# The mid phase's branch join on VectorE, with its partial sum staged in PSUM for the first half of the steps

A Trainium2 kernel in raw Bass, reviewed for correctness before it was run.

## The reference

~~~python
import numpy as np
import jax
import jax.numpy as jnp
def _softmax(x, axis=-1):
    return jax.nn.softmax(x, axis=axis)
def _gelu(x):
    return jax.nn.gelu(x, approximate=True)
def _silu(x):
    return jax.nn.silu(x)
def _sigmoid(x):
    return jax.nn.sigmoid(x)
def _layernorm(x, axis=-1, eps=1e-5):
    m = jnp.mean(x, axis=axis, keepdims=True)
    v = jnp.var(x, axis=axis, keepdims=True)
    return (x - m) / jnp.sqrt(v + eps)
def _scatter_add(tgt, idx, src, axis=0):
    return tgt.at[idx].add(src)
def _segment_sum(src, seg, n):
    return jax.ops.segment_sum(src, seg, n)
kernel_name = 'mk_conv_attn_hybrid_d2_conv_nchw256_356722'
def setup_inputs(seed: int = 0):
    np.random.seed(seed)
    _w = jnp.asarray
    def _rec_inputs():
        import jax
        import jax.numpy as jnp
        _gk = jax.random.key(seed)
        x = -0.0009438 + 1 * jax.random.normal(jax.random.fold_in(_gk, 1), (2, 256, 48, 48), jnp.float32)
        return x
    x = _rec_inputs()
    def _L0_conv_setup():
        import jax, jax.numpy as jnp
        import numpy as np
        def _ln(x, g, b, eps=1e-05):
            m = jnp.mean(x, -1, keepdims=True)
            xc = x - m
            v = jnp.mean(xc * xc, -1, keepdims=True)
            return xc * jax.lax.rsqrt(v + eps) * g + b
        def _ss2d(x, in_W, conv_W, conv_b, x_proj_W, dt_W, dt_b, A_logs, Ds, og, ob, out_W):
            B, H, Wd, _ = x.shape
            Di = in_W.shape[1]
            K = x_proj_W.shape[0]
            R = dt_W.shape[2]
            N = (x_proj_W.shape[1] - R) // 2
            x = x @ in_W
            x = x.transpose(0, 3, 1, 2)
            x = jax.lax.conv_general_dilated(x, conv_W, (1, 1), 'SAME', feature_group_count=Di, dimension_numbers=('NCHW', 'OIHW', 'NCHW'))
            x = jax.nn.silu(x + conv_b[None, :, None, None])
            L = H * Wd
            x0 = x.reshape(B, Di, L)
            x1 = x.transpose(0, 1, 3, 2).reshape(B, Di, L)
            xs = jnp.stack([x0, x1, x0[..., ::-1], x1[..., ::-1]], 1)
            dbl = jnp.einsum('bkdl,kcd->bkcl', xs, x_proj_W)
            dts, Bmat, Cmat = jnp.split(dbl, [R, R + N], axis=2)
            delta = jax.nn.softplus(jnp.einsum('bkrl,kdr->bkdl', dts, dt_W) + dt_b[None, :, :, None])
            A = -jnp.exp(A_logs).reshape(K, Di, N)
            d_t = delta.transpose(3, 0, 1, 2)
            u_t = xs.transpose(3, 0, 1, 2)
            B_t = Bmat.transpose(3, 0, 1, 2)
            C_t = Cmat.transpose(3, 0, 1, 2)
            def step(h, inp):
                d, u, Bv, Cv = inp
                dA = jnp.exp(d[..., None] * A)
                h = h * dA + (d * u)[..., None] * Bv[:, :, None, :]
                return (h, jnp.einsum('bkdn,bkn->bkd', h, Cv))
            h0 = jnp.zeros((B, K, Di, N), x.dtype)
            _, ys = jax.lax.scan(step, h0, (d_t, u_t, B_t, C_t))
            ys = ys.transpose(1, 2, 3, 0)
            ys = ys + xs * Ds.reshape(1, K, Di, 1)
            y = ys[:, 0] + ys[:, 2, :, ::-1]
            y2 = ys[:, 1] + ys[:, 3, :, ::-1]
            y = y + y2.reshape(B, Di, Wd, H).transpose(0, 1, 3, 2).reshape(B, Di, L)
            y = y.reshape(B, Di, H, Wd).transpose(0, 2, 3, 1)
            y = _ln(y, og, ob)
            return y @ out_W
        def _pvm(x, ln_g, ln_b, skip_scale, proj_W, proj_b, in_W, conv_W, conv_b, x_proj_W, dt_W, dt_b, A_logs, Ds, onorm_g, onorm_b, out_W):
            x = x.transpose(0, 2, 3, 1)
            xn = _ln(x, ln_g, ln_b)
            branches = jnp.split(xn, 4, axis=3)
            outs = [_ss2d(xi, in_W, conv_W, conv_b, x_proj_W, dt_W, dt_b, A_logs, Ds, onorm_g, onorm_b, out_W) + skip_scale * xi for xi in branches]
            y = jnp.concatenate(outs, -1)
            y = _ln(y, ln_g, ln_b)
            y = y @ proj_W + proj_b
            return y.transpose(0, 3, 1, 2)
        key = jax.random.key(seed)
        ks = jax.random.split(key, 16)
        B, C, H, W = (2, 256, 48, 48)
        Dm, Di, R, N, K, Co = (C // 4, C // 2, 4, 16, 4, 256)
        dt = jax.random.uniform(ks[10], (K, Di), minval=0.001, maxval=0.1)
        return {'x': jax.random.normal(ks[0], (B, C, H, W), jnp.float32), 'ln_g': jnp.ones((C,), jnp.float32), 'ln_b': jnp.zeros((C,), jnp.float32), 'skip_scale': jnp.ones((1,), jnp.float32), 'proj_W': jax.random.normal(ks[1], (C, Co), jnp.float32) * C ** (-0.5), 'proj_b': jnp.zeros((Co,), jnp.float32), 'in_W': jax.random.normal(ks[2], (Dm, Di), jnp.float32) * Dm ** (-0.5), 'conv_W': jax.random.normal(ks[3], (Di, 1, 3, 3), jnp.float32) * 0.2, 'conv_b': jax.random.normal(ks[4], (Di,), jnp.float32) * 0.02, 'x_proj_W': jax.random.normal(ks[5], (K, R + 2 * N, Di), jnp.float32) * Di ** (-0.5), 'dt_W': jax.random.normal(ks[6], (K, Di, R), jnp.float32) * R ** (-0.5), 'dt_b': dt + jnp.log(-jnp.expm1(-dt)), 'A_logs': jnp.log(jnp.tile(jnp.arange(1, N + 1, dtype=jnp.float32), (K * Di, 1))), 'Ds': jnp.ones((K * Di,), jnp.float32), 'onorm_g': jnp.ones((Di,), jnp.float32), 'onorm_b': jnp.zeros((Di,), jnp.float32), 'out_W': jax.random.normal(ks[7], (Di, Dm), jnp.float32) * Di ** (-0.5)}
    _L0_conv_all = _L0_conv_setup()
    _L0_conv_in = {k: v for k, v in _L0_conv_all.items() if k in ('ln_g', 'ln_b', 'skip_scale', 'proj_W', 'proj_b', 'in_W', 'conv_W', 'conv_b', 'x_proj_W', 'dt_W', 'dt_b', 'A_logs', 'Ds', 'onorm_g', 'onorm_b', 'out_W', )}
    del _L0_conv_all
    def _L1_attn_setup():
        import jax, jax.numpy as jnp
        import numpy as np
        TEMPERATURE = 1.0
        W_BLEND = 0.8
        EPS = 1e-12
        def _l2norm(x):
            n = jnp.sqrt(jnp.sum(x * x, axis=-1, keepdims=True))
            return x / jnp.maximum(n, EPS)
        key = jax.random.key(seed)
        feats = jax.random.normal(key, (4, 2048, 256), dtype=jnp.float32)
        return {'feats': feats}
    _L1_attn_all = _L1_attn_setup()
    _L1_attn_in = {k: v for k, v in _L1_attn_all.items() if k in ()}
    del _L1_attn_all
    def _L1_ffn_setup():
        import jax, jax.numpy as jnp
        import numpy as np
        B, T, D, H, E = (16, 4096, 256, 512, 8)
        key = jax.random.key(seed)
        ks = jax.random.split(key, 5)
        x = jax.random.normal(ks[0], (B, T, D), dtype=jnp.float32)
        gate_w = jax.random.normal(ks[1], (D, E), dtype=jnp.float32) * 0.02
        gate_b = jnp.zeros((E,), dtype=jnp.float32)
        W1 = jax.random.normal(ks[2], (E, D, H), dtype=jnp.float32) * 0.02
        b1 = jnp.zeros((E, H), dtype=jnp.float32)
        W2 = jax.random.normal(ks[3], (E, H, D), dtype=jnp.float32) * 0.02
        b2 = jnp.zeros((E, D), dtype=jnp.float32)
        return {'x': x, 'gate_w': gate_w, 'gate_b': gate_b, 'W1': W1, 'b1': b1, 'W2': W2, 'b2': b2}
    _L1_ffn_all = _L1_ffn_setup()
    _L1_ffn_in = {k: v for k, v in _L1_ffn_all.items() if k in ('gate_w', 'gate_b', 'W1', 'b1', 'W2', 'b2', )}
    del _L1_ffn_all
    return {
        "x": x,
        "L0_conv_ln_g": _L0_conv_in["ln_g"],
        "L0_conv_ln_b": _L0_conv_in["ln_b"],
        "L0_conv_skip_scale": _L0_conv_in["skip_scale"],
        "L0_conv_proj_W": _L0_conv_in["proj_W"],
        "L0_conv_proj_b": _L0_conv_in["proj_b"],
        "L0_conv_in_W": _L0_conv_in["in_W"],
        "L0_conv_conv_W": _L0_conv_in["conv_W"],
        "L0_conv_conv_b": _L0_conv_in["conv_b"],
        "L0_conv_x_proj_W": _L0_conv_in["x_proj_W"],
        "L0_conv_dt_W": _L0_conv_in["dt_W"],
        "L0_conv_dt_b": _L0_conv_in["dt_b"],
        "L0_conv_A_logs": _L0_conv_in["A_logs"],
        "L0_conv_Ds": _L0_conv_in["Ds"],
        "L0_conv_onorm_g": _L0_conv_in["onorm_g"],
        "L0_conv_onorm_b": _L0_conv_in["onorm_b"],
        "L0_conv_out_W": _L0_conv_in["out_W"],
        "L1_ffn_gate_w": _L1_ffn_in["gate_w"],
        "L1_ffn_gate_b": _L1_ffn_in["gate_b"],
        "L1_ffn_W1": _L1_ffn_in["W1"],
        "L1_ffn_b1": _L1_ffn_in["b1"],
        "L1_ffn_W2": _L1_ffn_in["W2"],
        "L1_ffn_b2": _L1_ffn_in["b2"],
    }
def reference(x, L0_conv_ln_g, L0_conv_ln_b, L0_conv_skip_scale, L0_conv_proj_W, L0_conv_proj_b, L0_conv_in_W, L0_conv_conv_W, L0_conv_conv_b, L0_conv_x_proj_W, L0_conv_dt_W, L0_conv_dt_b, L0_conv_A_logs, L0_conv_Ds, L0_conv_onorm_g, L0_conv_onorm_b, L0_conv_out_W, L1_ffn_gate_w, L1_ffn_gate_b, L1_ffn_W1, L1_ffn_b1, L1_ffn_W2, L1_ffn_b2):
    import jax
    import jax.numpy as jnp
    def _L0_conv_ref(x, ln_g, ln_b, skip_scale, proj_W, proj_b, in_W, conv_W, conv_b, x_proj_W, dt_W, dt_b, A_logs, Ds, onorm_g, onorm_b, out_W):
        import jax, jax.numpy as jnp
        import numpy as np
        def _ln(x, g, b, eps=1e-05):
            m = jnp.mean(x, -1, keepdims=True)
            xc = x - m
            v = jnp.mean(xc * xc, -1, keepdims=True)
            return xc * jax.lax.rsqrt(v + eps) * g + b
        def _ss2d(x, in_W, conv_W, conv_b, x_proj_W, dt_W, dt_b, A_logs, Ds, og, ob, out_W):
            B, H, Wd, _ = x.shape
            Di = in_W.shape[1]
            K = x_proj_W.shape[0]
            R = dt_W.shape[2]
            N = (x_proj_W.shape[1] - R) // 2
            x = x @ in_W
            x = x.transpose(0, 3, 1, 2)
            x = jax.lax.conv_general_dilated(x, conv_W, (1, 1), 'SAME', feature_group_count=Di, dimension_numbers=('NCHW', 'OIHW', 'NCHW'))
            x = jax.nn.silu(x + conv_b[None, :, None, None])
            L = H * Wd
            x0 = x.reshape(B, Di, L)
            x1 = x.transpose(0, 1, 3, 2).reshape(B, Di, L)
            xs = jnp.stack([x0, x1, x0[..., ::-1], x1[..., ::-1]], 1)
            dbl = jnp.einsum('bkdl,kcd->bkcl', xs, x_proj_W)
            dts, Bmat, Cmat = jnp.split(dbl, [R, R + N], axis=2)
            delta = jax.nn.softplus(jnp.einsum('bkrl,kdr->bkdl', dts, dt_W) + dt_b[None, :, :, None])
            A = -jnp.exp(A_logs).reshape(K, Di, N)
            d_t = delta.transpose(3, 0, 1, 2)
            u_t = xs.transpose(3, 0, 1, 2)
            B_t = Bmat.transpose(3, 0, 1, 2)
            C_t = Cmat.transpose(3, 0, 1, 2)
            def step(h, inp):
                d, u, Bv, Cv = inp
                dA = jnp.exp(d[..., None] * A)
                h = h * dA + (d * u)[..., None] * Bv[:, :, None, :]
                return (h, jnp.einsum('bkdn,bkn->bkd', h, Cv))
            h0 = jnp.zeros((B, K, Di, N), x.dtype)
            _, ys = jax.lax.scan(step, h0, (d_t, u_t, B_t, C_t))
            ys = ys.transpose(1, 2, 3, 0)
            ys = ys + xs * Ds.reshape(1, K, Di, 1)
            y = ys[:, 0] + ys[:, 2, :, ::-1]
            y2 = ys[:, 1] + ys[:, 3, :, ::-1]
            y = y + y2.reshape(B, Di, Wd, H).transpose(0, 1, 3, 2).reshape(B, Di, L)
            y = y.reshape(B, Di, H, Wd).transpose(0, 2, 3, 1)
            y = _ln(y, og, ob)
            return y @ out_W
        def _pvm(x, ln_g, ln_b, skip_scale, proj_W, proj_b, in_W, conv_W, conv_b, x_proj_W, dt_W, dt_b, A_logs, Ds, onorm_g, onorm_b, out_W):
            x = x.transpose(0, 2, 3, 1)
            xn = _ln(x, ln_g, ln_b)
            branches = jnp.split(xn, 4, axis=3)
            outs = [_ss2d(xi, in_W, conv_W, conv_b, x_proj_W, dt_W, dt_b, A_logs, Ds, onorm_g, onorm_b, out_W) + skip_scale * xi for xi in branches]
            y = jnp.concatenate(outs, -1)
            y = _ln(y, ln_g, ln_b)
            y = y @ proj_W + proj_b
            return y.transpose(0, 3, 1, 2)
        return _pvm(x, ln_g, ln_b, skip_scale, proj_W, proj_b, in_W, conv_W, conv_b, x_proj_W, dt_W, dt_b, A_logs, Ds, onorm_g, onorm_b, out_W)
    def _L1_attn_ref(feats):
        import jax, jax.numpy as jnp
        import numpy as np
        TEMPERATURE = 1.0
        W_BLEND = 0.8
        EPS = 1e-12
        def _l2norm(x):
            n = jnp.sqrt(jnp.sum(x * x, axis=-1, keepdims=True))
            return x / jnp.maximum(n, EPS)
        B, N, C = feats.shape
        f = _l2norm(feats.reshape(B * N, C))
        scores = jnp.matmul(f, f.T) / TEMPERATURE
        attn = jax.nn.softmax(scores, axis=-1)
        feats_att = jnp.matmul(attn, f)
        feats_fcm = f * W_BLEND + feats_att * (1.0 - W_BLEND)
        return _l2norm(feats_fcm.reshape(B, N, C))
    def _L1_ffn_ref(x, gate_w, gate_b, W1, b1, W2, b2):
        import jax, jax.numpy as jnp
        import numpy as np
        B, T, D, H, E = (16, 4096, 256, 512, 8)
        Bb, Tt, Dd = x.shape
        Ee = gate_w.shape[1]
        xf = x.reshape(-1, Dd)
        N = xf.shape[0]
        logits = xf @ gate_w + gate_b
        probs = jax.nn.softmax(logits, axis=-1)
        top2_vals, top2_idx = jax.lax.top_k(probs, 2)
        cw = jnp.zeros((N, Ee), dtype=xf.dtype).at[jnp.arange(N)[:, None], top2_idx].add(top2_vals)
        def step(acc, params):
            w1, bb1, w2, bb2, we = params
            h = jax.nn.gelu(xf @ w1 + bb1, approximate=False)
            y = h @ w2 + bb2
            return (acc + we[:, None] * y, None)
        out, _ = jax.lax.scan(step, jnp.zeros_like(xf), (W1, b1, W2, b2, cw.T))
        return out.reshape(Bb, Tt, Dd)
    def _gn(v, G=32, eps=1e-5):
        B_, C_, H_, W_ = v.shape
        g = v.reshape(B_, G, C_ // G, H_, W_)
        m = jnp.mean(g, axis=(2, 3, 4), keepdims=True)
        s = jnp.var(g, axis=(2, 3, 4), keepdims=True)
        return ((g - m) / jnp.sqrt(s + eps)).reshape(v.shape)
    def _ln_c(v, eps=1e-6):
        m = jnp.mean(v, axis=1, keepdims=True)
        s = jnp.var(v, axis=1, keepdims=True)
        return (v - m) / jnp.sqrt(s + eps)
    def _ln_t(v, eps=1e-5):
        m = jnp.mean(v, axis=-1, keepdims=True)
        s = jnp.var(v, axis=-1, keepdims=True)
        return (v - m) / jnp.sqrt(s + eps)
    def _to_tokens(v):
        B_, C_, H_, W_ = v.shape
        return v.reshape(B_, C_, H_ * W_).transpose(0, 2, 1)
    def _from_tokens(t, like):
        B_, C_, H_, W_ = like.shape
        return t.transpose(0, 2, 1).reshape(B_, C_, H_, W_)
    x = _L0_conv_ref(x, L0_conv_ln_g, L0_conv_ln_b, L0_conv_skip_scale, L0_conv_proj_W, L0_conv_proj_b, L0_conv_in_W, L0_conv_conv_W, L0_conv_conv_b, L0_conv_x_proj_W, L0_conv_dt_W, L0_conv_dt_b, L0_conv_A_logs, L0_conv_Ds, L0_conv_onorm_g, L0_conv_onorm_b, L0_conv_out_W)
    t = _to_tokens(x)
    t = t + _L1_attn_ref(_ln_t(t))
    t = t + _L1_ffn_ref(_ln_t(t), L1_ffn_gate_w, L1_ffn_gate_b, L1_ffn_W1, L1_ffn_b1, L1_ffn_W2, L1_ffn_b2)
    x = _from_tokens(t, x)
    return x
_drawn_inputs = setup_inputs
def setup_inputs(seed=0):
    import zlib
    import numpy as np
    out = dict(_drawn_inputs(seed))
    spreads = {'L0_conv_ln_g': (1.0, 0.2),
     'L0_conv_ln_b': (0.0, 0.1),
     'L0_conv_proj_b': (0.0, 0.1),
     'L0_conv_Ds': (1.0, 0.6),
     'L0_conv_onorm_g': (1.0, 0.2),
     'L0_conv_onorm_b': (0.0, 0.1),
     'L1_ffn_gate_b': (0.0, 0.666),
     'L1_ffn_b1': (0.0, 0.8),
     'L1_ffn_b2': (0.0, 0.364)}
    factors = {'L0_conv_x_proj_W': 4.426,
     'L0_conv_dt_W': 8.0,
     'L0_conv_dt_b': 8.0,
     'L0_conv_A_logs': 6.862,
     'L1_ffn_W1': 3.347,
     'L1_ffn_W2': 3.122}
    for name, (base, spread) in spreads.items():
        noise = np.random.default_rng([zlib.crc32(name.encode()), seed]).standard_normal(out[name].shape)
        drawn = base * np.exp(spread * noise) if base else spread * noise
        out[name] = jnp.asarray(drawn.astype(out[name].dtype))
    for name, factor in factors.items():
        out[name] = (out[name] * factor).astype(out[name].dtype)
    return out
~~~

## The kernel before

This version passed the check below.

Parts that the change does not touch are left out, as marked.

~~~python
import math
from contextlib import ExitStack
import concourse.bass as bass
from concourse import mybir
F32 = mybir.dt.float32
BF16 = mybir.dt.bfloat16
F32R = mybir.dt.float32r
U32 = mybir.dt.uint32
I32 = mybir.dt.int32
ALU = mybir.AluOpType
ACT = mybir.ActivationFunctionType
AX = mybir.AxisListType
B, C, H, W = 2, 256, 48, 48
L = H * W
NT = B * L
BR = 4
U = B * BR
DM = C // BR
D = 128
K = 4
R, N = 4, 16
WC = 768
NCH = L // WC
HW_ = WC // 2
STEPS = K * NCH
PAIRS = 2
STACK = 128
PIECE = 512
SOFT = (4, 12)
WARM = (1, 3, 5, 7, 9, 11, 13, 15)
HARD = tuple(n for n in range(N) if n not in SOFT + WARM)
NB = WC // 128
FLIP, HEAT = 10, 2
TT = 384
NTT = NT // TT
TPI = L // TT
QT = 512
NQ = NT // QT
KB = NT // 128
E, HF = 8, 512
HB = HF // 128
TILES = 2 * NT // 128 + E - 1
FAR = 8192
BROWS = 40
ROUND = 12582912.0
LOG_EXP = "natural_log_exp_and_others"
class Space:
    def __init__(self, nc, ctx, tag):
        self.nc, self.ctx, self.tag = nc, ctx, tag
    def sb(self, name, shape, dt=F32):
        return self.ctx.enter_context(self.nc.sbuf_tensor(f"{self.tag}_{name}", shape, dt))
    def ps(self, name, shape, dt=F32):
        return self.ctx.enter_context(self.nc.psum_tensor(f"{self.tag}_{name}", shape, dt))
    def sem(self, name):
        return self.nc.alloc_semaphore(f"{self.tag}_{name}")
# ... lines 56 to 60 left out
def setup_phase(nc, P, w, keep):
    with ExitStack() as ctx:
# ... lines 63 to 109 left out
        def _(pool):
# ... lines 111 to 121 left out
            for part in range(2):
                pool.wait_ge(ident_set, part + 1)
                v = sel_f32[:, :, :]
                pool.affine_select(out=v, in_=v, compare_op=ALU.not_equal, fill=1.0, base=-N * part,
# ... lines 126 to 142 left out
        def _(dve):
# ... lines 144 to 147 left out
            dve.wait_ge(pool_set, 4)
            dve.tensor_scalar(keep["a_neg"][:, :, :], a_exp[:, :, :], -1.0, None, ALU.mult).then_inc(a_done, 1)
            for dx in range(3):
                for half in range(2):
# ... lines 152 to 162 left out
def norm_phase(nc, tag, src, dst, keep):
    LN = 6
    with ExitStack() as ctx:
# ... lines 166 to 176 left out
        STEP = 8
# ... lines 178 to 243 left out
def delta_phase(nc, P, keep):
    with ExitStack() as ctx:
# ... lines 246 to 268 left out
        G = U * PAIRS
        IG = 2 * L // PIECE
        CG = 2 * NCH
        LOGS = 3
        SLOTS = (1, 2, 4, 5, 7, 8)
# ... lines 274 to 337 left out
        def _(pe):
            def convolve(unit, t, first, last):
# ... lines 340 to 343 left out
                RB = TT // W
# ... lines 345 to 350 left out
                for n in range(first, last):
                    dx, one = taps[n]
                    a, b = max(0, 1 - dx), min(W, W + 1 - dx)
                    if one:
                        lhs, rows = keep["w_one"][:, dx, :], slice(r0 + 2, r0 + 2 + RB)
                    else:
                        lhs, rows = keep["w_pair"][:, dx, :], slice(r0, r0 + RB)
                    mm = pe.matmul(ov[:, :, a:b], lhs, iv[:, rows, a + dx - 1:b + dx - 1], start=n == 0, stop=n == 5)
                if last == 6:
                    mm.then_inc(c_full, 1)
            def project(g, b):
                u, p = divmod(g, PAIRS)
                m = TPI * g + b
                if b == 0:
                    if p == 0:
                        pe.wait_ge(xs_ready, u + 1)
                    else:
                        pe.wait_ge(xt_ready, u + 1)
                if m:
                    pe.wait_ge(lo_done, m)
                    pe.wait_ge(even_taken, (m + 1) // 2)
                x = xs[u % 3] if p == 0 else xt[u % 2]
                pe.matmul(ps_b[:, 0:TT], keep["w_bc"][:, p, :], x[:, b * TT:b * TT + TT], start=True, stop=True).then_inc(b_full, 1)
            def expand(g, i):
# ... lines 375 to 488 left out
        def _(pool):
# ... lines 490 to 500 left out
            def drive(g, j):
                u, p = divmod(g, PAIRS)
                at, c = slice(j * WC, j * WC + WC), j % NCH
                x = xs[u % 3] if p == 0 else xt[u % 2]
                pool.wait_ge(de_done, CG * g + j + 1)
                pool.tensor_tensor(du[g % 2][:, at], de[g % 2][:, at], x[:, c * WC:c * WC + WC], ALU.mult).then_inc(du_done, 1)
# ... lines 507 to 515 left out
def scan_phase(nc, P, keep):
    with ExitStack() as ctx:
        s = Space(nc, ctx, "scan")
        ring = lambda name, n, shape=(128, WC), dt=F32: [s.sb(f"{name}{i}", list(shape), dt) for i in range(n)]
        CR, SR, PR, HR, DR, WR = 6, 2, 3, 6, 4, 2
        dd = ring("dd", 2, (128, 2, WC))
# ... lines 522 to 528 left out
        ps_p = [s.ps(f"ps_p{i}", [128, 1024]) for i in range(PR)]
        ps_y = s.ps("ps_y", [128, 1024])
        dd_here = [s.sem(f"dd_here{i}") for i in range(2)]
        c_here = [s.sem(f"c_here{i}") for i in range(CR)]
# ... lines 533 to 537 left out
        STEP = STEPS
        TILES = STEP * N
        NH, NS, NW = STEP * len(HARD), STEP * len(SOFT), STEP * len(WARM)
        steps = [(p + 2 * r, (NCH - 1 - c if r else c), c == 0, r) for p in range(PAIRS) for r in range(2) for c in range(NCH)]
        hard_at = lambda t: (t // N) * len(HARD) + sum(n in HARD for n in range(t % N))
        soft_at = lambda t: (t // N) * len(SOFT) + sum(n in SOFT for n in range(t % N))
        warm_at = lambda t: (t // N) * len(WARM) + sum(n in WARM for n in range(t % N))
        cool_at = lambda t: t - soft_at(t)
        place = lambda t: (t // N) * (N + 1) + t % N + (t % N >= FLIP)
        flip_place = lambda st: st * (N + 1) + FLIP
        tile_at = {place(t): t for t in range(-N, STEP * N)}
        cool = {cool_at(t): t for t in range(-N, STEP * N) if t % N not in SOFT}
        pieces = [(0, 512), (512, WC)]
        AHEAD, BEHIND, EARLY = 3, 8, 5
        block = ctx.enter_context(nc.Block())
        @block.sync
        def _(sp):
# ... lines 555 to 571 left out
            def unit(u, first, last):
                for t in range(TILES):
# ... lines 574 to 588 left out
                    if n == N - 1 and (st or not first):
                        sp.wait_ge(y_taken, u * STEP + st + 1)
                        if st:
                            store(u, st - 1)
                        else:
                            store(u - 1, STEP - 1)
                    if first and t == 0:
# ... lines 596 to 619 left out
        def _(pe):
# ... lines 621 to 652 left out
            def sum_up(u, t):
# ... lines 654 to 657 left out
                for lo, hi in pieces:
                    mm = pe.matmul(ps_y[:, lo:hi], keep["ident"][:, :], hc[t % HR][:, lo:hi], start=n == 0, stop=n == N - 1)
                mm.then_inc(sum_done, 1)
            def unit(u, first, last):
# ... lines 662 to 686 left out
        def _(act):
            def take_y(u, st):
                act.wait_ge(sum_done, u * TILES + st * N + N + HR)
                act.wait_ge(y_out[st % 2], u * (16 * STEP // 2) + 16 * (st // 2) + 16)
                act.activation(y[st % 2][:, :], ps_y[:, 0:WC], ACT.Copy).then_inc(y_taken, 1)
            def read_flip(u, st, first):
                act.wait_ge(flip_full, u * STEP + st + 1)
                if not first or st > 1:
                    act.wait_ge(warm_done, u * NW + (st - 1) * len(WARM))
                place = flip_place(st - 1) if st else flip_place(STEP - 1) - STEP * (N + 1)
                act.activation(du_t[st % 2][:, :], ps_p[place % PR][:, 0:WC + NB * N], ACT.Copy).then_inc(flip_read, 1)
            def heat(u, t, first):
# ... lines 699 to 708 left out
            def unit(u, first, last):
                for t in range(TILES):
# ... lines 711 to 730 left out
                    if n in SOFT:
# ... lines 732 to 735 left out
                        if before % (N + 1) == FLIP:
                            act.wait_ge(flip_read, u * STEP + before // (N + 1) + 3)
                        else:
                            act.wait_ge(scan_done, u * TILES + tile_at[before] + 1 + 3)
                    else:
                        dst = da[cool_at(t) % DR][:, :]
                        if not (first and cool_at(t) < DR):
# ... lines 743 to 756 left out
        def _(dve):
# ... lines 758 to 764 left out
            def scan(u, t, first):
# ... lines 766 to 771 left out
                elif n in WARM:
                    dve.wait_ge(turned_done, u * NW + warm_at(t) + 1)
                    x, y = da[cool_at(t) % DR], ps_p[place(t) % PR]
                else:
                    dve.wait_ge(bu_done, u * NS + soft_at(t) + 1)
                    x, y = ps_p[place(t) % PR], bu[soft_at(t) % SR]
                if not first or t >= N:
                    dve.wait_ge(hc_done, u * TILES + t - N + 1)
                    dve.wait_ge(scan_done, u * TILES + t - N + 1 + 3)
                view = (lambda a: a[:, WC - 1::-1] if a.shape[1] == WC else a[:, 0:WC][:, WC - 1::-1]) if back else (lambda a: a[:, 0:WC])
                at = 0 if back else WC - 1
                start = 0.0 if fresh else h[n][:, at:at + 1]
                dve.tensor_tensor_scan(view(h[n]), view(x), view(y), start, ALU.mult, ALU.add).then_inc(scan_done, 1)
            def unit(u, first):
# ... lines 786 to 833 left out
def mid_phase(nc, P, w, keep, f_hi, f_lo, o_t):
    S = U * NCH
    HALF = S // 2
    with ExitStack() as ctx:
        s = Space(nc, ctx, "mid")
        NR, AR, XR = 4, 3, 3
        nat = [s.sb(f"nat{i}", [128, 3, WC]) for i in range(NR)]
        tur = [[f[:, d, L:2 * L].bitcast(F32) for d in range(2)] for f in (f_hi, f_lo)]
        xn = s.sb("xn", [128, XR, WC])
        z = o_t
        a = [s.sb(f"a{i}", [128, WC]) for i in range(AR)]
        q = [s.sb(f"q{i}", [128, 2, TT]) for i in range(AR)]
        sq, tc, x1 = ([s.sb(f"{n}{i}", [128, 2, TT]) for i in range(2)] for n in ("sq", "tc", "x1"))
        lg = [s.sb(f"lg{i}", [128, TT]) for i in range(2)]
# ... lines 848 to 852 left out
        out_w, proj_w, onorm_g, onorm_b, skip, ds4, proj_b = (keep[n] for n in ("out_w", "proj_w", "onorm_g", "onorm_b", "skip", "ds4", "proj_b"))
        d_sum = s.sb("d_sum", [128, 1])
        ps_c, ps_z, ps_x, ps_y = (s.ps(n, [128, 2, 512]) for n in ("ps_c", "ps_z", "ps_x", "ps_y"))
        summed, made, mixed, took, folded, b_full = (s.sem(n) for n in ("summed", "made", "mixed", "took", "folded", "b_full"))
        nat_here = [s.sem(f"nat_here{i}") for i in range(NR)]
        tur_here, x1_out = ([s.sem(f"{n}{i}") for i in range(2)] for n in ("tur_here", "x1_out"))
        xn_here = [s.sem(f"xn_here{i}") for i in range(XR)]
        n_done, b_done, a1_done, a_done, c_full, z_full, sq_done, var_full, ln_done, rs_done, t_done, xb_done, z_done = (
            s.sem(n) for n in ("n_done", "b_done", "a1_done", "a_done", "c_full", "z_full", "sq_done", "var_full", "ln_done",
                               "rs_done", "t_done", "xb_done", "z_done"))
        cz_full, s1_done, v1_full, v_full, l1_done, r1_done, tv_done, vc_full, tc_done, x1_done = (
# ... lines 864 to 868 left out
        xnd = P["xn"].rearrange("b (r c) l -> (b r) c l", r=BR)
        both = lambda x: x.unsqueeze(1).to_broadcast([128, 2, TT])
        flat = lambda x: x.rearrange("p a b -> p (a b)")
        rows = lambda st: slice(64 * (st // NCH % 2), 64 * (st // NCH % 2) + 64)
        def z_at(st):
            u, c = divmod(st, NCH)
            b, r = divmod(u, BR)
            return z[rows(st), r // 2, b * L + c * WC:b * L + c * WC + WC]
        def sets(j):
            return (ps_x, ps_y) if j < TPI or j % 2 == 0 else (ps_c, ps_z)
        def before(j):
            return j - 1 if j <= TPI else j - 2
        def z_needed(j):
            b, t = divmod(j, TPI)
            return NCH * (BR * b + BR - 1) + t * TT // WC + 1
        @block.sync
        def _(sp):
            def load_nat(st):
                u, c = divmod(st, NCH)
                if st >= NR:
                    sp.wait_ge(a1_done, st - NR + 1)
                for n, view in enumerate((yd[u, 0, c], yd[u, 2, c], P["xs"][u][:, c * WC:c * WC + WC])):
                    sp.dma_start(nat[st % NR][:, n, :], view).then_inc(nat_here[st % NR], 16)
            def load_tur(u):
                if u >= 2:
# ... lines 894 to 910 left out
        def _(pool):
            for st in range(S):
                u, c = divmod(st, NCH)
                pool.wait_ge(nat_here[st % NR], 48 * (st // NR) + 48)
                if st >= AR:
                    pool.wait_ge(c_full, st - AR + 1)
                    pool.wait_ge(z_full, st - AR + 1)
                pool.tensor_tensor(a[st % AR][:, :], nat[st % NR][:, 0, :], nat[st % NR][:, 1, :], ALU.add).then_inc(n_done, 1)
                pool.wait_ge(tur_here[u % 2], 32 * (u // 2) + 32)
                if st >= AR:
                    pool.wait_ge(z_done, st - AR + 1)
                v1, v3 = turned(tur[u % 2][0], c * WC, WC), turned(tur[u % 2][1], c * WC, WC)
                pool.tensor_tensor(flat(q[st % AR][:, :, :]).rearrange("p (a b) -> p a b", b=W), v1, v3, ALU.add).then_inc(b_done, 1)
        @block.tensor
        def _(pe):
            def center(st):
                pe.wait_ge(a_done, st + 1)
                if st:
                    pe.wait_ge(ln_done, st)
                for n in range(2):
                    mm = pe.matmul(ps_c[:, n, 0:TT], cen_d[:, :], a[st % AR][:, n * TT:n * TT + TT], start=True, stop=True)
                mm.then_inc(c_full, 1)
            def mix_out(st):
                if st:
                    pe.wait_ge(t_done, st)
                for n in range(2):
                    mm = pe.matmul(ps_z[:, n, 0:TT], flat(mix[:, :, :]), a[st % AR][:, n * TT:n * TT + TT], start=True, stop=True)
                mm.then_inc(z_full, 1)
            def variance(st):
                pe.wait_ge(sq_done, st + 1)
                for n in range(2):
                    mm = pe.matmul(ps_c[:, n, 0:TT], keep["ones_c"][:, :], q[st % AR][:, n, :], start=True, stop=True)
                mm.then_inc(var_full, 1)
            def z_of(j, h):
                return z[:, h, j * TT:j * TT + TT]
            def center_z(j):
# ... lines 947 to 953 left out
                for o in range(2):
                    for h in range(2):
                        mm = pe.matmul(px[:, o, 0:TT], (cen_same if h == o else cen_other)[:, :], z_of(j, h), start=h == 0, stop=h == 1)
                mm.then_inc(cz_full, 1)
            def variance_z(j):
# ... lines 959 to 988 left out
            pe.matmul(ps_z[:, 0, 0:DM], cen_d[:, :], g_out[:, :], start=True, stop=True).then_inc(mixed, 1)
            pe.matmul(ps_z[:, 1, 0:1], flat(out2[:, :, :]), onorm_b[:, :], start=True, stop=True).then_inc(mixed, 1)
            for o in range(2):
                for h in range(2):
                    mm = pe.matmul(ps_x[:, o, 0:C], (cen_same if h == o else cen_other)[:, :], g_proj[:, h, :], start=h == 0, stop=h == 1)
            mm.then_inc(mixed, 1)
            for o in range(2):
                for h in range(2):
                    mm = pe.matmul(ps_y[:, 0, o:o + 1], proj_w[:, h, o * 128:o * 128 + 128], keep["ln_b"][:, h:h + 1], start=h == 0, stop=h == 1)
            mm.then_inc(mixed, 1)
            pe.wait_ge(folded, 1)
            for h in range(2):
                mm = pe.matmul(ps_y[:, 1, 0:1], keep["ones_c"][:, :], bp[:, h:h + 1], start=h == 0, stop=h == 1)
            mm.then_inc(b_full, 1)
            pe.wait_ge(took, 3)
            for st in range(S):
                center(st)
                mix_out(st)
                if st < HALF:
                    variance(st)
                elif st % 2 == 0:
                    j = (st - HALF) // 2
                    if j == 0:
                        pe.wait_ge(folded, 4)
# ... lines 1013 to 1015 left out
                    project(j)
                else:
                    j = (st - HALF) // 2
                    project_centered(j)
                    variance(st)
# ... lines 1021 to 1035 left out
        def _(act):
# ... lines 1037 to 1040 left out
            def square(st):
                act.wait_ge(c_full, st + 1)
                act.activation(q[st % AR][:, :, :], ps_c[:, :, 0:TT], ACT.Square).then_inc(sq_done, 1)
            def spread(st):
                act.wait_ge(var_full, st + 1)
                act.activation(q[st % AR][:, :, :], ps_c[:, :, 0:TT], ACT.Ln, scale=C / D, bias=keep["eps"][:, 0:1]).then_inc(ln_done, 1)
                act.wait_ge(ln_done, st + 1)
                act.activation(q[st % AR][:, :, :], q[st % AR][:, :, :], ACT.Exp, scale=-0.5).then_inc(rs_done, 1)
            def square_z(j):
                px, _ = sets(j)
# ... lines 1051 to 1087 left out
            for st in range(S):
                j = (st - HALF) // 2
                scale_skip(st)
                square(st)
                if st < HALF:
                    spread(st)
                elif st % 2 == 0:
                    if j:
                        round_f(j - 1)
                    square_z(j)
                    spread(st)
                    spread_z(j)
                else:
                    if j == 0:
                        act.wait_ge(folded, 5)
                    bias_x1(j)
                    square_x(j)
                    store_x1(j)
                    spread(st)
                    invert(j)
            square_z(TPI)
            round_f(TPI - 1)
            square_z(TPI + 1)
            for j in range(TPI, 2 * TPI, 2):
                for i in (j, j + 1):
                    spread_z(i)
                for i in (j, j + 1):
                    bias_x1(i)
                for i in (j, j + 1):
                    square_x(i)
                for i in (j, j + 1):
                    store_x1(i)
                if j + 2 < 2 * TPI:
                    for i in (j + 2, j + 3):
                        square_z(i)
                for i in (j, j + 1):
                    invert(i)
                for i in (j, j + 1):
                    round_f(i)
            for k in range(2):
                act.wait_ge(x1_out[k], 16 * TPI)
        @block.vector
        def _(dve):
            def join(st):
                dve.wait_ge(n_done, st + 1)
                dve.scalar_tensor_tensor(a[st % AR][:, :], nat[st % NR][:, 2, :], d_sum[:, 0:1], a[st % AR][:, :],
                                         ALU.mult, ALU.add).then_inc(a1_done, 1)
                dve.wait_ge(a1_done, st + 1)
                dve.wait_ge(b_done, st + 1)
                dve.tensor_tensor(a[st % AR][:, :], a[st % AR][:, :], flat(q[st % AR][:, :, :]), ALU.add).then_inc(a_done, 1)
            def put_z(st):
                p = rows(st)
                dve.wait_ge(z_full, st + 1)
                dve.wait_ge(rs_done, st + 1)
                dve.tensor_tensor(q[st % AR][p, :, :], q[st % AR][p, :, :], ps_z[p, :, 0:TT], ALU.mult).then_inc(t_done, 1)
                dve.wait_ge(t_done, st + 1)
                dve.wait_ge(xb_done, st + 1)
                dve.tensor_tensor(z_at(st), flat(q[st % AR][p, :, :]), xn[p, st % XR, :], ALU.add).then_inc(z_done, 1)
            def scale_x1(j):
                px, _ = sets(j)
                dve.wait_ge(v_full, j + 1)
                dve.wait_ge(r1_done, j + 1)
                if j >= 2:
                    dve.wait_ge(x1_out[j % 2], 16 * (j // 2))
                dve.tensor_tensor(x1[j % 2][:, :, :], px[:, :, 0:TT], both(lg[j % 2][:, :]), ALU.mult).then_inc(tv_done, 1)
            def scale_centered(j):
                _, py = sets(j)
                dve.wait_ge(vc_full, j + 1)
                dve.wait_ge(r1_done, j + 1)
                if j >= 2:
                    dve.wait_ge(lo_done, j - 1)
                dve.tensor_tensor(tc[j % 2][:, :, :], py[:, :, 0:TT], both(lg[j % 2][:, :]), ALU.mult).then_inc(tc_done, 1)
            def guard(j):
                _, py = sets(j)
                dve.wait_ge(ss_full, j + 1)
                dve.wait_ge(tc_done, j + 1)
                dve.wait_ge(tv_done, j + 1)
                dve.tensor_scalar(lg[j % 2][:, :], py[:, 0, 0:TT], 1e-29, None, ALU.max).then_inc(mx_done, 1)
            def unit_length(j):
                dve.wait_ge(sc_done, j + 1)
                dve.wait_ge(s2_done, j + 1)
                for h in range(2):
                    last = dve.scalar_tensor_tensor(tc[j % 2][:, h, :], tc[j % 2][:, h, :], bpc[:, h:h + 1], lg[j % 2][:, :], ALU.add, ALU.mult)
                last.then_inc(f_done, 1)
            def rest_f(j):
                dve.wait_ge(hi_done, j + 1)
                at = slice(j * TT, j * TT + TT)
                dve.tensor_tensor(f_lo[:, :, at], tc[j % 2][:, :, :], f_hi[:, :, at].bitcast(F32), ALU.subtract).then_inc(lo_done, 1)
            dve.wait_ge(keep["mid_here"], 16 * 7)
            dve.tensor_reduce(d_sum[:, :], ds4[:, :], AX.X, ALU.add).then_inc(summed, 1)
            dve.scalar_tensor_tensor(cen_d[:, :], keep["ones_c"][:, :], -C / D, keep["ident"][:, :], ALU.mult, ALU.add).then_inc(made, 1)
            dve.tensor_scalar(g_out[:, :], out_w[:, :], onorm_g[:, 0:1], None, ALU.mult).then_inc(made, 1)
            for n in range(2):
                last = dve.tensor_copy(out2[:, n, :], out_w[:, :])
            last.then_inc(made, 1)
# ... lines 1183 to 1189 left out
            dve.tensor_copy(bz[:, :], ps_z[:, 1, 0:1]).then_inc(took, 1)
            dve.tensor_tensor(bp[:, :], ps_y[:, 0, 0:2], proj_b[:, :], ALU.add).then_inc(folded, 1)
            dve.tensor_copy(mp[:, :, :], ps_x[:, :, 0:C]).then_inc(folded, 1)
            dve.wait_ge(folded, 2)
            dve.tensor_reduce(rm[:, :], mp[:, :, :], AX.X, ALU.add).then_inc(folded, 1)
# ... lines 1195 to 1198 left out
            dve.wait_ge(b_full, 1)
            dve.tensor_tensor(bpc[:, :], bp[:, :], ps_y[:, 1, 0:1].to_broadcast([128, 2]), ALU.subtract).then_inc(folded, 1)
            dve.wait_ge(summed, 1)
            join(0)
            for st in range(S):
                j = (st - HALF) // 2
                if st + 1 < S:
                    join(st + 1)
                if st < HALF:
                    put_z(st)
                elif st % 2 == 0:
# ... lines 1210 to 1214 left out
                    scale_x1(j)
                else:
                    if j == 0:
                        dve.wait_ge(folded, 5)
# ... lines 1219 to 1234 left out
def attention_phase(nc, keep, f_hi, f_lo, t_hi, t_lo, o_t, den):
    with ExitStack() as ctx:
# ... lines 1237 to 1247 left out
        def _(pe):
            for n in range(KB):
                if n >= 4:
                    pe.wait_ge(moved, n - 3)
                f = f_hi if n < KB // 2 else f_lo
                for q in range(4):
                    j, h = 2 * (n % (KB // 2)) + q // 2, q % 2
# ... lines 1255 to 1286 left out
        def _(dve):
            for n in range(KB):
                dve.wait_ge(turned, n + 1)
                t, j = (t_hi if n < KB // 2 else t_lo), 2 * (n % (KB // 2))
                dve.tensor_copy(t[:, j:j + 2, :].rearrange("p a c -> p (a c)"), ps_s[n % 4][:, :]).then_inc(moved, 1)
            with dve.Fori(0, NQ) as q:
# ... lines 1293 to 1303 left out
def blend_phase(nc, P, w, keep, t_hi, t_lo, o_t, den, w1_hi, w1_lo, route):
    PB = 2
    GR = KB // PB
    MR, XB = 2 * PB, 4
    with ExitStack() as ctx:
# ... lines 1309 to 1317 left out
        waste = [s.sb(f"waste{i}", [128, C]) for i in range(PB)]
        ps_o, ps_x, ps_t = ([s.ps(f"{n}{i}", [128, 512]) for i in range(2)] for n in ("ps_o", "ps_x", "ps_t"))
        ps_g = [s.ps(f"ps_g{i}", [128, 512]) for i in range(2)]
        slot = lambda x, n: x[n // 2 % 2][:, n % 2 * C:n % 2 * C + C]
        x1_here, stored = ([s.sem(f"{n}{i}") for i in range(XB)] for n in ("x1_here", "stored"))
        raw_here = [s.sem(f"raw_here{i}") for i in range(2)]
# ... lines 1324 to 1330 left out
        block = ctx.enter_context(nc.Block())
        blk = lambda n: o_t[:, :, n * 128:n * 128 + 128]
        half = lambda v: v.rearrange("p (h c) -> p h c", h=2)
        part = lambda x, q: x[:, q * PB:q * PB + PB]
        lg, top, idx, iota, gw, gb = (route[n] for n in ("lg", "top", "idx", "iota", "gw", "gb"))
        @block.sync
# ... lines 1337 to 1388 left out
        def _(pe):
# ... lines 1390 to 1396 left out
            def turn_x1(q):
                if q >= 2:
                    pe.wait_ge(x2_done, PB * (q - 1))
                for n in range(q * PB, q * PB + PB):
                    pe.wait_ge(x1_here[n % XB], 16 * (n // XB + 1))
                    for h in range(2):
                        mm = pe.transpose(slot(ps_x, n)[:, h * 128:h * 128 + 128], x1[n % XB][:, h, :], keep["ident"][:, :])
                    mm.then_inc(x_full, 1)
            def turn_out(q):
# ... lines 1406 to 1434 left out
        def _(act):
# ... lines 1436 to 1443 left out
            def invert(q):
                act.wait_ge(mx_done, q + 1)
                act.activation(part(lm, q), part(mx, q), ACT.Ln, scale=2.0 ** 40).then_inc(lm_done, 1)
                act.wait_ge(lm_done, q + 1)
                act.activation(part(inv, q), part(lm, q), ACT.Exp, scale=-0.5, bias=keep["ln_2_20"][:, 0:1]).then_inc(inv_done, 1)
            def spread(q):
                act.wait_ge(nm_done, q + 1)
                for n in range(q * PB, q * PB + PB):
                    act.activation(half(waste[n % PB][:, :]), blk(n), ACT.Square, bias=nm[:, n:n + 1], accum_out=vs[:, n:n + 1]).then_inc(var_done, 1)
                act.wait_ge(var_done, PB * (q + 1))
                act.activation(part(lv, q), part(vs, q), ACT.Ln, scale=1.0 / C, bias=keep["eps"][:, 0:1]).then_inc(lv_done, 1)
                act.wait_ge(lv_done, q + 1)
                act.activation(part(rs, q), part(lv, q), ACT.Exp, scale=-0.5).then_inc(rs_done, 1)
            def cut(n):
                act.wait_ge(raw_here[n % 2], 16 * (n // 2 + 1))
# ... lines 1459 to 1472 left out
        def _(dve):
# ... lines 1474 to 1478 left out
            def add_unit(q):
                dve.wait_ge(inv_done, q + 1)
                dve.wait_ge(x_full, PB * (q + 1))
                for n in range(q * PB, q * PB + PB):
                    dve.scalar_tensor_tensor(blk(n), half(m[n % MR]), inv[:, n:n + 1], half(slot(ps_x, n)), ALU.mult, ALU.add).then_inc(x2_done, 1)
            def copy_out(q):
                dve.wait_ge(t_full, PB * (q + 1))
# ... lines 1486 to 1488 left out
            def guard(q):
                dve.wait_ge(ss_done, PB * (q + 1))
                dve.tensor_scalar(part(mx, q), part(ss, q), 1e-24 / 0.64, None, ALU.max).then_inc(mx_done, 1)
            def center(q):
                dve.wait_ge(mean_done, PB * (q + 1))
                dve.tensor_scalar(part(nm, q), part(sm, q), -1.0 / C, None, ALU.mult).then_inc(nm_done, 1)
            def norm(q):
                dve.wait_ge(rs_done, q + 1)
# ... lines 1497 to 1534 left out
def gate_phase(nc, P, w, keep, we, route):
    NB_ = 6
    JC = 2 * KB
    NH = JC // NB_
    with ExitStack() as ctx:
        s = Space(nc, ctx, "gate")
        raw = [s.sb(f"raw{i}", [128, 2 * HF]) for i in range(2)]
        rows = s.sb("rows", [BROWS, HF + C])
        small = lambda name, n=E, dt=F32: s.sb(name, [128, KB, n], dt)
        dif = route["lg"]
        dif2, ex2, pick = (small(n, 2) for n in ("dif2", "ex2", "pick"))
# ... lines 1546 to 1549 left out
        row, row1 = s.sb("row", [128, 1]), s.sb("row1", [128, 1])
        part = s.sb("part", [128, 1])
        slot, qt, rt = (s.sb(n, [128, 2 * KB]) for n in ("slot", "qt", "rt"))
        cnt, num, cum, base = (s.sb(n, [128, E]) for n in ("cnt", "num", "cum", "base"))
# ... lines 1554 to 1571 left out
        lg, top, idx, iota = (route[n] for n in ("lg", "top", "idx", "iota"))
        wide = lambda x: x.to_broadcast([128, KB, E])
        piece = lambda n, end: we["w2" + end][:, n * HB * C:(n + 1) * HB * C]
        @block.sync
        def _(sp):
# ... lines 1577 to 1650 left out
        def _(dve):
# ... lines 1652 to 1662 left out
            dve.tensor_scalar(row1[:, :], row[:, :], 1.0, None, ALU.add).then_inc(row_done, 1)
            dve.tensor_scalar(part[:, :], row[:, :], 32.0, 32.0, ALU.is_ge, ALU.mult).then_inc(step_done, 1)
            dve.wait_ge(count_full, 1)
            for c in range(2):
# ... lines 1667 to 1669 left out
            dve.wait_ge(const_done, 4)
            flat = lambda x: x[:, :, :, :].rearrange("p e c j -> p (e c j)")
            dve.tensor_tensor_scan(flat(run), flat(mask), flat(tot), 0.0, ALU.mult, ALU.add).then_inc(rank_done, 1)
            dve.wait_ge(step_done, 4)
            dve.tensor_tensor(part[:, :], row[:, :], part[:, :], ALU.subtract).then_inc(step_done, 1)
            dve.tensor_scalar(spare[:, :], spare[:, :], row[:, 0:1], None, ALU.add)
            dve.wait_ge(rank_done, 2)
# ... lines 1677 to 1730 left out
            dve.wait_ge(step_done, 5)
            dve.tensor_scalar(we["sel"][:, :], own[0:BROWS, :], part[0:BROWS, 0:1], None, ALU.is_equal)
            dve.wait_ge(out_done, 2)
            dve.reciprocal(inv[:, :, :], sm[:, :, :]).then_inc(out_done, 1)
# ... lines 1735 to 1749 left out
def expert_phase(nc, P, keep, acc, we, table, out):
    with ExitStack() as ctx:
        s = Space(nc, ctx, "moe")
        ring = lambda name, n, shape, dt=F32: [s.sb(f"{name}{i}", shape, dt) for i in range(n)]
        XR, YR = 3, 3
        xy = s.sb("xy", [128, XR + YR, C])
# ... lines 1756 to 1760 left out
        TR = 3
        yb = [[s.sb(f"yb{i}{c}", [128, TT // 128, C])[:, :, :] for c in range(2 - i)] for i in range(TR - 1)] + [[xy[:, c * 3:c * 3 + 3, :] for c in range(2)]]
        yb[1].append(table[:, 0:2 * TT].rearrange("p (a c) -> p a c", c=C))
        ps_x, ps_h, ps_t, ps_y = ([s.ps(f"{n}{i}", [128, 512]) for i in range(2)] for n in ("ps_x", "ps_h", "ps_t", "ps_y"))
        came = [s.sem(f"came{i}") for i in range(XR)]
        sent = [s.sem(f"sent{i}") for i in range(YR)]
# ... lines 1767 to 1771 left out
        BL = TT // 128
# ... lines 1773 to 1810 left out
        def _(pe):
            def turn_x(i):
# ... lines 1813 to 1815 left out
                for h in range(2):
                    mm = pe.transpose(ps_x[i % 2][:, h * 128:h * 128 + 128], xg[i % XR][:, h * 128:h * 128 + 128], keep["ident"][:, :])
                mm.then_inc(x_turned, 1)
            def up(i, e):
# ... lines 1820 to 1839 left out
            def down(i, e):
                if i >= 2:
                    pe.wait_ge(y_moved, i - 1)
                o = ps_y[i % 2][:, 0:C]
                pe.matmul(o, sel[i % 3][:, :], we["rows"][:, HF:HF + C], start=True, stop=False)
                pe.wait_ge(hl_done, i + 1)
# ... lines 1846 to 1864 left out
            for t in range(NTT):
# ... lines 1866 to 1868 left out
                for h in range(2):
                    o = (ps_x if h == 0 else ps_h)[t % 2]
                    for a in range(BL):
                        mm = pe.transpose(o[:, a * 128:a * 128 + 128], yb[t % TR][0][:, a, h * 128:h * 128 + 128], keep["ident"][:, :])
                mm.then_inc(back_done, 1)
        @block.scalar
        def _(act):
            def cut_x(i):
                act.wait_ge(x_turned, i + 1)
                if i >= 2:
                    act.wait_ge(up_done, i - 1)
                act.activation(x_hi[i % 2][:, :, :].rearrange("p a b -> p (a b)"), ps_x[i % 2][:, 0:C], ACT.Copy).then_inc(xh_done, 1)
            cut_x(0)
            for i in range(TILES):
# ... lines 1883 to 1896 left out
            for t in range(NTT):
                act.wait_ge(back_done, t + 1)
                for h in range(2):
                    act.activation(acc[:, h, t * TT:t * TT + TT], (ps_x if h == 0 else ps_h)[t % 2][:, 0:TT], ACT.Copy).then_inc(out_done, 1)
                store(t)
            act.wait_ge(out_gone, 16 * NTT)
        @block.vector
        def _(dve):
            def cut_x(i):
                dve.wait_ge(xh_done, i + 1)
                v = lambda x: x[:, :, :].rearrange("p a b -> p (a b)")
                dve.tensor_tensor(v(x_lo[i % 2]), ps_x[i % 2][:, 0:C], v(x_hi[i % 2]).bitcast(F32), ALU.subtract).then_inc(xl_done, 1)
            def move_y(i):
                dve.wait_ge(down_done, i + 1)
                if i >= YR:
                    dve.wait_ge(sent[i % YR], 16 * (i // YR))
                dve.tensor_copy(yo[i % YR][:, :], ps_y[i % 2][:, 0:C]).then_inc(y_moved, 1)
            cut_x(0)
            for i in range(TILES):
# ... lines 1916 to 1919 left out
                dve.wait_ge(hh_done, i + 1)
                v = lambda x: x[:, :, :].rearrange("p a b -> p (a b)")
                dve.tensor_tensor(v(h_lo[i % 2]), ps_t[i % 2][:, :], v(h_hi[i % 2]).bitcast(F32), ALU.subtract).then_inc(hl_done, 1)
            move_y(TILES - 1)
            half = lambda v: v.rearrange("p (h c) -> p h c", h=2)
            def join(t):
                dve.wait_ge(y_here[t % TR], 32 * (t // TR + 1))
# ... lines 1927 to 1938 left out
def conv_attn_hybrid_kernel(nc, x, w0, w1, out):
    dram = lambda name, shape, dt=F32: nc.dram_tensor(name, shape, dt).ap()
    P = {
# ... lines 1942 to 1951 left out
    with ExitStack() as ctx:
# ... lines 1953 to 1967 left out
        keep |= {name: params.enter_context(nc.sbuf_tensor("keep_" + name, shape, F32, side="right")) for name, shape in mid_shapes.items()}
# ... lines 1969 to 1981 left out
        f_hi, f_lo = (feats.enter_context(nc.sbuf_tensor(n, [128, 2, NT], F32R, side="right")) for n in ("f_hi", "f_lo"))
# ... lines 1983 to 1987 left out
        t_hi, t_lo = (turns.enter_context(nc.sbuf_tensor(n, [128, KB, C], F32R)) for n in ("t_hi", "t_lo"))
        den = turns.enter_context(nc.sbuf_tensor("den", [128, KB, NQ], F32))
# ... lines 1990 to 1992 left out
        we = {n: at_right(nc.sbuf_tensor(n, [128, E * 2 * HF], F32R, side="right")) for n in ("w1_hi", "w1_lo")}
# ... lines 1994 to 2004 left out
def kernel(**inputs):
# ... lines 2006 to 2010 left out
    for name, value in inputs.items():
        a = _np.ascontiguousarray(value)
        arrays[f"in_{name}"] = a
        args[name] = nc.dram_tensor(f"in_{name}", a.shape, mybir.dt.from_np(a.dtype), kind="ExternalInput").ap()
    out = nc.dram_tensor("out_x", (B, C, H, W), F32, kind="ExternalOutput").ap()
# ... lines 2016 to 2019 left out
~~~

## The change

The join adds the skip term and the two scan directions into `a` with two VectorE instructions per step. For steps below `HALF`, the change sends the first result to `ps_x` or `ps_y`, which the main loop leaves idle until the z pipeline starts. The second instruction then reads one operand from PSUM and one from SBUF, so it no longer takes two SBUF inputs. Odd and even steps alternate between the two PSUM tensors, and later steps keep the in-place path through `a`.

~~~diff
--- before.py
+++ after.py
@@ -1129,13 +1129,14 @@
         @block.vector
         def _(dve):
             def join(st):
                 dve.wait_ge(n_done, st + 1)
-                dve.scalar_tensor_tensor(a[st % AR][:, :], nat[st % NR][:, 2, :], d_sum[:, 0:1], a[st % AR][:, :],
-                                         ALU.mult, ALU.add).then_inc(a1_done, 1)
+                v = lambda x: x[:, :].rearrange("p (n t) -> p n t", n=2)
+                part = (ps_x if st % 2 else ps_y)[:, :, 0:TT] if st < HALF else v(a[st % AR])
+                dve.scalar_tensor_tensor(part, v(nat[st % NR][:, 2, :]), d_sum[:, 0:1], v(a[st % AR]), ALU.mult, ALU.add).then_inc(a1_done, 1)
                 dve.wait_ge(a1_done, st + 1)
                 dve.wait_ge(b_done, st + 1)
-                dve.tensor_tensor(a[st % AR][:, :], a[st % AR][:, :], flat(q[st % AR][:, :, :]), ALU.add).then_inc(a_done, 1)
+                dve.tensor_tensor(v(a[st % AR]), part, q[st % AR][:, :, :], ALU.add).then_inc(a_done, 1)
             def put_z(st):
                 p = rows(st)
                 dve.wait_ge(z_full, st + 1)
                 dve.wait_ge(rs_done, st + 1)
~~~

## The check

The check is the build for the chip, then a run in the instruction-level simulator with its race detector on. The run must end, and the outputs must be finite and agree with the reference within bounds. The ways it can end:

A. it passes
B. a data race: two accesses to the same memory (SBUF, PSUM or DRAM) that nothing orders, a PSUM bank conflict among them
C. a semaphore race: a wait that different increments can meet, or an increment or clear that is not ordered with a wait and can change what the wait sees
D. deadlock or hang: instructions wait on each other for ever, whether the build finds the cycle, the simulator stops, or the run times out
E. NaN or inf turns up in an output or on the way
F. wrong values: finite, but they differ from the reference by more than the check allows
G. a read of memory that was never written or still holds another tile's data, or an access out of bounds
H. the build refuses the kernel: no space, an operand or instruction that the hardware rules do not allow, or a check of the builder such as low-precision accumulation
I. the chip stops the program with an error

## The review, before the run

Sizes: `S` = 24, `HALF` = 12, `TPI` = 6, `TT` = 384. `ps_c`, `ps_z`, `ps_x` and `ps_y` take two banks each, eight in all. The new intermediate uses both banks of `ps_y` on even steps and both banks of `ps_x` on odd steps, for steps 0 to 11.

**Shapes and operand rules.** `v(...)` turns 768 columns into [128, 2, 384], which matches `[:, :, 0:TT]` and `q`. The output is fp32, a 4-byte dtype, as the Trainium skill's PSUM page requires of a VectorE write. The second instruction has one PSUM input (`part`) and one SBUF input (`q`), within that page's limit of one. Safe.

**Inside one join.** The second instruction reads `part` and overwrites `a`, which the first instruction read. `dve.wait_ge(a1_done, st + 1)` orders both. `nat` is still released by `a1_done`. No count changes and no wait is added, so there is no new deadlock.

**Reuse between joins.** `join(st+1)` writes the tensor that `join(st-1)` read. Before it, `put_z(st-1)` waited for `z_full >= st`. PE reaches that `mix_out` only after `center(st-1)` waited for `a_done >= st`, so the read has completed. Example: `join(2)` follows `put_z(0)`, whose `z_full >= 1` implies `a_done >= 1`. Safe for every trip up to `join(11)`.

**Handover to the z pipeline.** `sets(j)` gives `ps_x, ps_y` for j < 6, first used at step 12. `center(12)` waits for `a_done >= 13`, so every PSUM join is over before PE writes `ps_x` or `ps_y` there. `join(12)` already takes the SBUF path. Those matmuls set `start` on their first pass, so data left by VectorE is overwritten. Safe.

**Handover from the setup.** This is the doubtful place.
- `join(1)` takes `ps_x`. Its last setup reader is the `mp` copy, the second `folded` increment, and `dve.wait_ge(folded, 2)` covers it.
- `join(0)` takes `ps_y`. PE's last write there is ordered by `dve.wait_ge(b_full, 1)`. The `bp` read is covered by `folded >= 2`.
- The last reader of `ps_y` is `dve.tensor_tensor(bpc[:, :], bp[:, :], ps_y[:, 1, 0:1].to_broadcast([128, 2]), ALU.subtract).then_inc(folded, 1)`. This is the fifth `folded` increment.
- After it come only `dve.wait_ge(summed, 1)`, which an early reduce satisfies, and `n_done >= 1` from GpSimd, which depends on loads alone. `join(0)` then writes `ps_y[:, :, 0:TT]`, which includes column 0 of bank 1.
- VectorE waits for `folded >= 5` only at step 13. Nothing but program order separates the `bpc` read from the `join(0)` write.

Does the checker accept program order on one engine for a write after a read? The code suggests it does not:
- `scale_centered` waits on VectorE's own `lo_done` before overwriting `tc`, which only `rest_f`'s read makes necessary.
- `guard` waits on VectorE's own `tv_done` before overwriting `lg`.
- `read_flip` appears to wait on ScalarE's own `warm_done` before overwriting `du_t`.
- The blend phase gives its discarded output `PB` buffers, so that even two writes by one engine stay apart.

The alternation of `ps_x` and `ps_y` follows the same discipline, but the first trip lacks it. The Trainium skill's VectorE page says the pipeline drain is no data-visibility fence for a read after a write. It does not settle a write after a read, so some doubt remains. Before the change, `join(0)` touched only `a`, so the missing wait did not matter. `dve.wait_ge(folded, 5)` before `join(0)` would close it.

**Numerics.** The fp32 sums and their order are unchanged. On silicon the `bpc` read would most likely finish first, so wrong values are unlikely.

**Uninitialised reads.** Every element of `part` is written before it is read. Safe.

The place that deserves the least trust is the first `join(0)` write to `ps_y`, directly after the `bpc` read.

Chances: A 36%, B 56%, C 1%, D 1%, E 1%, F 2%, G 1%, H 2%, I 0%.

Forecast: B

## The result

The version failed with a data race.

~~~text
RaceCondition: Single-core race (core 0)
WRITE(mid_ps_y) without proper synchronization with prior op READ(mid_ps_y) which is DVE instruction #2812, but this WRITE is only synchronized with DVE instructions through #2809.
Prior Instruction I-26030 : DVE TensorTensor wait:S[mid_b_full]>=1 out=[dt.float32@mid_bpc_set:[[2, 128], [1, 2]]] in=[dt.float32@mid_bp_set:[[2, 128], [1, 2]], dt.float32@mid_ps_y_set+512:[[1024, 128], [0, 2]]] op=AluOpType.subtract  update:S[mid_folded]++1
Current Instruction I-26033 : DVE TensorScalarPtr wait:S[mid_n_done]>=1 out=[dt.float32@mid_ps_y_set:[[1024, 128], [512, 2], [1, 384]]] in=[dt.float32@mid_nat0_set+1536:[[2304, 128], [1, 768]], dt.float32@mid_d_sum_set:[[1, 128], [1, 1]], dt.float32@mid_a0_set:[[768, 128], [1, 768]]] op0=AluOpType.mult reverse0=False op1=AluOpType.add reverse1=False apply_transpose=False is_tensor_scalar_addr=False is_scalar_tensor_tensor=True is_tensor_tensor_scan=False negate_second_output=False  update:S[mid_a1_done]++1
~~~

## The repair

A later version passed the same check. Against the failing version:

~~~diff
--- before.py
+++ after.py
@@ -1125,19 +1125,19 @@
                 for i in (j, j + 1):
                     round_f(i)
             for k in range(2):
                 act.wait_ge(x1_out[k], 16 * TPI)
         @block.vector
         def _(dve):
             def join(st):
                 dve.wait_ge(n_done, st + 1)
                 v = lambda x: x[:, :].rearrange("p (n t) -> p n t", n=2)
-                part = (ps_x if st % 2 else ps_y)[:, :, 0:TT] if st < HALF else v(a[st % AR])
+                part = (ps_y if st % 2 else ps_x)[:, :, 0:TT] if st < HALF else v(a[st % AR])
                 dve.scalar_tensor_tensor(part, v(nat[st % NR][:, 2, :]), d_sum[:, 0:1], v(a[st % AR]), ALU.mult, ALU.add).then_inc(a1_done, 1)
                 dve.wait_ge(a1_done, st + 1)
                 dve.wait_ge(b_done, st + 1)
                 dve.tensor_tensor(v(a[st % AR]), part, q[st % AR][:, :, :], ALU.add).then_inc(a_done, 1)
             def put_z(st):
                 p = rows(st)
                 dve.wait_ge(z_full, st + 1)
                 dve.wait_ge(rs_done, st + 1)
                 dve.tensor_tensor(q[st % AR][p, :, :], q[st % AR][p, :, :], ps_z[p, :, 0:TT], ALU.mult).then_inc(t_done, 1)
~~~

## Why

**The fault.** For steps below `HALF`, the changed line `part = (ps_x if st % 2 else ps_y)[:, :, 0:TT] if st < HALF else v(a[st % AR])` sends even steps to `ps_y`. The first is `join(0)`, just before the main loop. Its first instruction writes columns 0 to 383 of both banks of `ps_y`.

Shortly before it in the same VectorE program stands `dve.tensor_tensor(bpc[:, :], bp[:, :], ps_y[:, 1, 0:1].to_broadcast([128, 2]), ALU.subtract).then_inc(folded, 1)`. It reads column 0 of bank 1 of `ps_y`. Between this read and the new write there are only two waits:

- `dve.wait_ge(summed, 1)` is met by a `tensor_reduce` early in the setup.
- `n_done >= 1`, inside `join(0)`, is met by GpSimd's first add. That add depends on `nat_here`, not on VectorE.

Neither implies that the `bpc` instruction has finished. The increment that would imply it is the `bpc` instruction's own one on `folded`. In the lines shown, VectorE first waits for `folded` to reach 5 at `j == 0` in the odd branch, which is step 13. Before the change `join(0)` wrote only `a[0]`, so the wait was not needed.

**The message.** The prior instruction is the subtract with output `mid_bpc_set` and input `mid_ps_y_set+512`. Element 512 is bank 1, column 0. The current instruction waits for `S[mid_n_done]>=1`, reads `mid_nat0_set` and `mid_a0_set`, and writes `mid_ps_y_set:[[1024, 128], [512, 2], [1, 384]]`. That is `join(0)`, and the two footprints share element 512.

The checker treats this read and the later write, both on VectorE, as unordered because no semaphore orders them. It reports the write as synchronized with VectorE only through #2809, while the read is #2812. Some VectorE setup lines between `dve.wait_ge(folded, 2)` and the `bpc` line are left out, so which wait gives #2809 is not settled. No wait that covers #2812 stands before the write.

**The repair.** One line changes: even steps now take `ps_x` and odd steps `ps_y`.

- `join(0)` writes `ps_x`. Its last reader among the setup lines shown is the `mp` copy, the second increment on `folded`. VectorE's own `dve.wait_ge(folded, 2)` already covers that read.
- `join(1)` is now the first to write `ps_y`. Before it, `join(0)` has run `dve.wait_ge(a1_done, st + 1)` with `st` = 0. The instruction that raises `a1_done` to 1 comes after the `bpc` read in VectorE's queue. The message's wording "through #2809" suggests that the checker counts such a wait as covering all earlier VectorE instructions, and the passing run agrees. So this existing wait orders the `bpc` read before the write of `ps_y`.

This is a cure rather than a silencing. The accesses are now separated by a completion wait, although the wait was written for another purpose. The Trainium skill's PSUM page describes the VectorE queue as strict FIFO and says an increment attached to an engine instruction fires on completion. The order still depends on step 0 taking `ps_x`: restoring the old parity brings the race back.

The handover to the z pipeline is unchanged by the swap. `center(12)` waits for `a_done >= 13`, which comes after all twelve PSUM joins.

A `dve.wait_ge(folded, 5)` before `join(0)` should also order the pair while keeping the first parity (not run).

## On a chip

Harm on a chip is unlikely but is not excluded by anything shown. The Trainium skill's VectorE page reports stale data for a read after a write on that engine without a semaphore, but measures no write after a read. By the code's access patterns the shared word is the 385th element that `join(0)` writes in each partition, while the earlier instruction reads only that one word of `ps_y`, twice.

## The review in hindsight

The review was right and named the exact pair that the tool reported. The deciding step was listing the setup's last reader of each PSUM tensor and then asking what stands between it and the first join: "Nothing but program order separates the `bpc` read from the `join(0)` write."

It then had to decide whether the checker accepts program order on one engine. It inferred from the existing self-waits in `scale_centered` and `guard` that it does not, and the run confirmed this.

It proposed a wait on `folded`. It did not notice that the `a1_done` wait inside `join(0)` already orders the `bpc` read before `join(1)`, so that swapping the two tensors would do without a new wait. That is an omission about the remedy, not an error about the fault.

## What to carry to other kernels

When a result is moved into a buffer that setup code used earlier, find the last setup reader of that buffer, even on the same engine, and name the semaphore wait or explicit drain between it and the first new write. This race detector does not accept program order on VectorE for a write after a read. Check the first trip separately, because the waits that protect later trips may not yet have run. Where two buffers alternate, which one goes first can decide whether an existing wait covers the handover.
